# A change to a kernel

A Trainium2 kernel in raw Bass. Each change is traced through the code before it is run; then its result is given, and at the end why.

## The inputs

The reference program's inputs, by name, type and shape:

~~~text
x: float32 [1, 2048, 256]
ctx_1024: float32 [1, 1601, 256]
mask_1x1xSxS2_ik0: int32 [1, 1, 2048, 1601]
L0_attn_Wq: float32 [256, 256]
L0_attn_Wk: float32 [256, 256]
L0_attn_Wv: float32 [256, 256]
L0_attn_q_gamma: float32 [16]
L0_attn_q_beta: float32 [16]
L0_attn_k_gamma: float32 [16]
L0_attn_k_beta: float32 [16]
L0_attn_Wo: float32 [256, 256]
L0_attn_bo: float32 [256]
L0_xattn_Wq: float32 [256, 256]
L0_xattn_bq: float32 [256]
L0_xattn_Wk: float32 [256, 256]
L0_xattn_bk: float32 [256]
L0_xattn_Wv: float32 [256, 256]
L0_xattn_bv: float32 [256]
L0_xattn_Wo: float32 [256, 256]
L0_xattn_bo: float32 [256]
L0_ffn_weight: float32 [256, 256]
L0_ffn_bias: float32 [256]
L1_attn_w_attn: float32 [768, 256]
L1_attn_b_attn: float32 [768]
L1_attn_w_proj: float32 [256, 256]
L1_attn_b_proj: float32 [256]
L1_attn_w_fc: float32 [1024, 256]
L1_attn_b_fc: float32 [1024]
L1_attn_w_mlp_proj: float32 [256, 1024]
L1_attn_b_mlp_proj: float32 [256]
L1_xattn_q_w: float32 [256, 256]
L1_xattn_q_b: float32 [256]
L1_xattn_k_w: float32 [256, 256]
L1_xattn_k_b: float32 [256]
L1_xattn_v_w: float32 [256, 256]
L1_xattn_v_b: float32 [256]
L1_xattn_o_w: float32 [256, 256]
L1_xattn_o_b: float32 [256]
L1_ffn_gate_w: float32 [8, 256]
L1_ffn_gate_bias: float32 [8]
L1_ffn_w1: float32 [8, 512, 256]
L1_ffn_w2: float32 [8, 256, 512]
L1_ffn_w3: float32 [8, 512, 256]
L1_ffn_sw1: float32 [512, 256]
L1_ffn_sw2: float32 [256, 512]
L1_ffn_sw3: float32 [512, 256]
~~~

## The kernel

This version passes the check below. Parts that the changes do not touch are left out, as marked.

~~~python
from contextlib import ExitStack, contextmanager
import numpy as np
import concourse.bass as bass
from concourse import mybir
F32 = mybir.dt.float32
BF16 = mybir.dt.bfloat16
F32R = mybir.dt.float32r
I32 = mybir.dt.int32
I16 = mybir.dt.int16
FP8 = mybir.dt.float8e4
ALU = mybir.AluOpType
ACT = mybir.ActivationFunctionType
AX = mybir.AxisListType.X
RMAX = bass.bass_isa.ReduceOp.max
P = 128
S = 2048
S2 = 1601
D = 256
H = 16
HD = D // H
NT = S // P
NT2 = -(-S2 // P)
NC = D // P
CH = 512
HALF = S // 2
KQ = HD * 6
KM = KQ + 3
Q_SCALE = HD ** -0.5
FF = 4 * D
NE = 9
INTER = 512
# ... lines 32 to 38 stand in the diff
@contextmanager
def phase(nc):
    number = nc.next_id()
    turns = PHASES_SO_FAR[id(nc)] = PHASES_SO_FAR.get(id(nc), 0) + 1
    first = FIRST_SEMAPHORE + PHASE_SEMAPHORES * (turns % 2)
    sems = []
    def sem(name):
        assert len(sems) < PHASE_SEMAPHORES
        sems.append(nc.alloc_semaphore(name=f"{name}_{number}", num=first + len(sems)))
        return sems[-1]
# ... lines 49 to 52 left out
class Chain:
    def __init__(self, eng, sem, start=0):
        self.eng, self.sem, self.n = eng, sem, start
    def link(self, ins):
        self.n += 1
        ins.then_inc(self.sem, 1)
        self.eng.wait_ge(self.sem, self.n)
def load_phase(nc, e):
    with phase(nc) as sem:
        loaded = sem("loaded")
        with nc.Block() as block:
            @block.sync
            def _(sp):
# ... lines 66 to 68 left out
                for dst, src in pairs:
                    sp.dma_start(dst, src).then_inc(loaded, 16)
# ... lines 71 to 80 left out
def attention_phase(nc, e, keys, causal, masked, loads, query, key, value, ahead, projection, normed, eps, kept=None,
                    masks_ahead=False, select=False, later=(), prefetch=()):
# ... lines 83 to 86 left out
        for half in range(2):
# ... lines 88 to 90 left out
    ns = len(slots)
# ... lines 92 to 95 left out
    nu = len(units)
    pieces_max = max(u[1] for u in units) + 1
    M_BANKS, S_FIRST, O_BANK, P_SLOTS = 3, 3, 7, 4
# ... lines 99 to 112 left out
    before = {n: share[ring[i - 1]] if i else 0 for i, n in enumerate(ring)}
    early_units = share[ns - 1]
    with ExitStack() as held, phase(nc) as sem:
        number = nc.next_id()
        slots_memory = held.enter_context(nc.sbuf_tensor(f"parts_{number}", [P, SLOTS * 5 * CH // 2], F32))[:, :]
# ... lines 118 to 123 left out
        unit_ready, unit_used, parts_set = sem("unit_ready"), sem("unit_used"), sem("parts_set")
        s_ready, exp_done, pv_done = sem("s_ready"), sem("exp_done"), sem("pv_done")
        front_made, v_kept, v_shifted, o_copied = sem("front_made"), sem("v_kept"), sem("v_shifted"), sem("o_copied")
        loaded, high, rest_made, middle, low = (sem(n) for n in ("loaded", "high", "rest_made", "middle", "low"))
        stored = [sem(f"stored{i}") for i in range(SLOTS)]
        o_out = [sem(f"o_out{i}") for i in range(2)]
        later_in, pads_set = sem("later_in"), sem("pads_set")
        sums_in, rec_made, rec_out, scaled = sem("sums_in"), sem("rec_made"), sem("rec_out"), sem("scaled")
# ... lines 132 to 138 stand in the diff
        O_PS = e.ps[:, O_BANK, :]
        heads_out = [slots_memory[:, c * S:(c + 1) * S] for c in range(NC)]
# ... lines 141 to 157 stand in the diff
            return e.ps[:, first:first + 2, :].rearrange("p a b -> p (a b)")
        def front_bank(item):
            return e.ps[:, S_FIRST + place[item] % FRONT, :]
        def store(eng, i):
            job, dst, o, a, n = work[i]
            eng.wait_ge(high, i + 1)
            eng.wait_ge(middle, i + 1)
            eng.wait_ge(low, i + 1)
            eng.dma_start(dst[8 * o:8 * o + 8, :, :, a:a + n].rearrange("h d s t -> (h d) s t"),
                          parts[:, i % SLOTS, :, 0:n]).then_inc(stored[i % SLOTS], 16)
        def stored_until(eng, count):
            for j in range(SLOTS):
# ... lines 170 to 175 stand in the diff
                def load(h):
                    b = h % 3
                    if keys % P and h < 3:
                        sp.wait_ge(pads_set, b + 1)
                    if h >= 3:
                        sp.wait_ge(s_ready, (h - 2) * ns)
                    row = 0
                    for n in (3, 2, 1):
                        for i in range(n):
                            sp.dma_start(ks[b][row:row + HD, 0:keys], e.kd[h, :, 3 - n, 0:keys]).then_inc(stack_in[b], 16)
                            sp.dma_start(qs[b][row:row + HD, :], e.qd[h, :, i, :]).then_inc(stack_in[b], 16)
# ... lines 187 to 193 left out
                        sp.dma_start(e.md[2 * i:2 * i + 2].rearrange("s t (b c) -> b (s t) c", b=4),
                                     e.mturn[:, 32 * i:32 * i + 32]).then_inc(max_out, 16)
                    sp.wait_ge(max_out, 32 * (h + 1))
                    sp.dma_start(qs[b][KQ:KM, :], e.md[0:3].rearrange("s t c -> s (t c)")).then_inc(max_in, 16)
# ... lines 198 to 224 stand in the diff
                    sp.dma_start(dst, src).then_inc(ahead_in, 16)
                for i in range(0, len(work), 2):
                    store(sp, i)
                    if i == n_first + 2:
                        stored_until(sp, n_first)
# ... lines 230 to 242 stand in the diff
                        for dst, src in later[2 * h - 4:2 * h - 2]:
                            sp.dma_start(dst, src).then_inc(later_in, 16)
                    if h == 9:
# ... lines 246 to 259 stand in the diff
                if masks_ahead:
                    sp.wait_ge(mask_chain, NT + 2 * NT2)
                for dst, src in prefetch:
                    sp.dma_start(dst, src).then_inc(fetched, 16)
                if prefetch:
                    sp.wait_ge(fetched, 16 * len(prefetch))
            @block.gpsimd
            def _(pool):
# ... lines 268 to 270 left out
                if v_bias:
                    if loads:
                        pool.wait_ge(loaded, 16 * len(loads))
                    shift = e.bv_row.rearrange("p (h d) -> p h d", h=H)
                    for t, (a, n) in enumerate(k_tiles):
                        pool.wait_ge(v_kept, t + 1)
                        nc.gpsimd.tensor_tensor(e.values[0:n, t, :, 0:HD], e.values[0:n, t, :, 0:HD],
                                                shift[0:n], ALU.add).then_inc(v_shifted, 1)
                def add_bias(t):
                    nc.gpsimd.tensor_tensor(residual[:, t, :], e.x_nat[:, t, :], e.b_row, ALU.add).then_inc(biased, 1)
# ... lines 281 to 284 left out
                if masks_ahead:
# ... lines 286 to 288 left out
                    for t in range(NT):
# ... lines 290 to 294 left out
                        if t < NT2:
                            rows = min(P, S2 - t * P)
                            nc.gpsimd.dma_start(given[0:rows, 0:S], e.d["maskT"][t * P:t * P + rows, :]).then_inc(mask_in, 16)
# ... lines 298 to 302 left out
                if select:
                    for h in range(H):
                        for n, (kt, rows, half, first, diagonal, last) in enumerate(slots):
                            if diagonal:
                                pool.wait_ge(exp_done, h * ns + n + 1)
# ... lines 308 to 313 left out
            def _(act):
                def copy_out(h):
                    act.wait_ge(pv_done, (h + 1) * nk)
                    if h >= 2:
                        act.wait_ge(o_out[h % 2], 80 * (h // 2))
                    nc.scalar.activation(e.osb[h % 2], O_PS, ACT.Copy).then_inc(o_copied, 1)
                def cut_high(i):
                    (w, bias, src), dst, o, a, n = work[i]
                    act.wait_ge(front_made, place["cut", i] + 1)
                    if i >= SLOTS:
                        act.wait_ge(stored[i % SLOTS], 16 * (i // SLOTS))
                    nc.scalar.activation(parts[:, i % SLOTS, 0, 0:n], front_bank(("cut", i))[:, 0:n], ACT.Identity,
                                         bias=0.0 if bias is None else bias[:, o:o + 1]).then_inc(high, 1)
                def cut_middle(i):
                    n = work[i][-1]
                    act.wait_ge(rest_made, i + 1)
                    nc.scalar.activation(parts[:, i % SLOTS, 1, 0:n], rest[:, i % SLOTS, 0:n], ACT.Copy).then_inc(middle, 1)
                if loads:
                    act.wait_ge(loaded, 16 * len(loads))
                for kind, i in front:
# ... lines 334 to 339 left out
                    else:
# ... lines 341 to 343 left out
                        nc.scalar.activation(e.values[0:n, i, :, 0:HD], source, ACT.Copy).then_inc(v_kept, 1)
                for h in range(H):
                    for n, (kt, rows, half, first, diagonal, last) in enumerate(slots):
                        g = h * ns + n
# ... lines 348 to 351 left out
                        nc.scalar.activation(e.prob[tile % P_SLOTS][0:rows, half * HALF + first:(half + 1) * HALF],
                                             S_PS(g)[0:rows, first:HALF], ACT.Exp, scale=Q_SCALE).then_inc(exp_done, 1)
                        if n == 0 and h:
                            copy_out(h - 1)
# ... lines 356 to 372 stand in the diff
                        nc.scalar.activation(e.xT[:, 0, (g - 1) * CH:g * CH], e.ps[:, PAIR_BANKS[2 * g - 2], :], ACT.Copy)
                act.wait_ge(turned_back, 2 * g + 1)
                nc.scalar.activation(e.xT[:, 0, g * CH:(g + 1) * CH], e.ps[:, PAIR_BANKS[2 * g], :], ACT.Copy)
            @block.tensor
            def _(pe):
# ... lines 378 to 399 left out
                def unit(h, u):
# ... lines 401 to 404 left out
                    if g >= M_BANKS:
                        pe.wait_ge(unit_used, g - M_BANKS + 1)
# ... lines 407 to 415 left out
                def scores(h, n):
                    kt, rows, half, first, diagonal, _ = slots[n]
# ... lines 418 to 442 left out
                def product(h, n):
                    kt, rows, _, _, _, _ = slots[n]
                    tile = h * nk + kt
                    pe.wait_ge(exp_done, h * ns + n + 1)
# ... lines 447 to 451 left out
                    for j in range(4):
# ... lines 453 to 456 left out
                        last = nc.tensor.matmul(O_PS[quarter(j, HD + 1), b0 * P:CH], e.values[0:rows, kt, h, :],
                                                weights[0:rows, b0:4, j, :], start=(kt == 0), stop=end)
                    last.then_inc(pv_done, 1)
                def open_totals(t):
                    bank = e.ps[:, PAIR_BANKS[t // 2], :]
                    nc.tensor.matmul(bank, e.ident, residual[:, t:t + 2, :].rearrange("p t c -> p (t c)"), start=True, stop=False)
# ... lines 463 to 473 stand in the diff
                        bank = e.ps[:, PAIR_BANKS[2 * g + c], :]
                        for i in range(4):
                            last = nc.tensor.transpose(bank[:, i * P:(i + 1) * P], normed[:, 4 * g + i, c * P:(c + 1) * P], e.ident)
                        last.then_inc(turned_back, 1)
                for kind, i in front:
                    if loads and (kind, i) == front[len(work) if work[0][0][0] is None else 0]:
                        pe.wait_ge(loaded, 16 * len(loads))
                    made(kind, i)
                for u in range(nu):
# ... lines 483 to 489 left out
                pe.wait_ge(parts_set, 4)
# ... lines 491 to 493 left out
                for h in range(H):
                    for n in range(ns):
                        if n + 2 < ns:
                            scores(h, n + 2)
                        elif h + 1 < H:
                            scores(h + 1, n + 2 - ns)
                        turned = h + (1 if n <= turn else 2)
                        now = range(before[n], share[n]) if turned < H else range(0)
                        middle = -(-len(now) // 2)
                        for u in now[:middle]:
                            unit(turned, u)
                        if slots[n][5]:
# ... lines 506 to 540 stand in the diff
                    (w, bias, src), dst, o, a, n = work[i]
                    bank = front_bank(("cut", i))[:, 0:n]
                    dve.wait_ge(high, i + 1)
                    if i >= SLOTS:
                        dve.wait_ge(low, i - SLOTS + 1)
                    if bias is None:
                        nc.vector.tensor_tensor(rest[:, i % SLOTS, 0:n], bank, parts[:, i % SLOTS, 0, 0:n],
# ... lines 548 to 552 left out
                def cut_low(i):
                    n = work[i][-1]
                    dve.wait_ge(middle, i + 1)
                    nc.vector.tensor_tensor(parts[:, i % SLOTS, 2, 0:n], rest[:, i % SLOTS, 0:n],
                                            parts[:, i % SLOTS, 1, 0:n], ALU.subtract).then_inc(low, 1)
                def unit(h, u):
# ... lines 559 to 561 left out
                    src = e.ps[:, g % M_BANKS, 0:w]
                    dst = e.mpart[h % 2][:, t, piece:piece + 1]
                    if masked:
                        if g >= 4:
                            dve.wait_ge(unit_used, g - 3)
                        nc.vector.tensor_tensor_reduce(out=e.scrap[:, g % 4, 0:w], in0=src, in1=e.mask_add[:, t, a:a + w],
                                                       scale=1.0, scalar=-3.0e38, op0=ALU.add, op1=ALU.max,
                                                       accum_out=dst).then_inc(unit_used, 1)
                    else:
                        nc.vector.tensor_reduce(dst, src, AX, ALU.max).then_inc(unit_used, 1)
                def finish_max(h, step):
                    high, middle, low = (e.mneg[:, i * NT:(i + 1) * NT] for i in range(3))
                    if step == 0:
                        dve.wait_ge(unit_used, (h + 1) * nu)
# ... lines 576 to 580 left out
                    elif step == 2:
                        made = nc.vector.scalar_tensor_tensor(out=e.mrest, in0=e.mfin, scalar=-1.0, in1=high,
# ... lines 583 to 585 left out
                    elif step == 4:
                        made = nc.vector.tensor_tensor(low, e.mrest, middle, ALU.subtract)
                    elif step == 5:
                        if h:
                            dve.wait_ge(max_out, 32 * h)
                        made = nc.vector.transpose(e.mturn, e.mneg)
                    made.then_inc(max_chain, 1)
                def invert(c):
                    dve.wait_ge(sums_in, 16 * (c + 1))
# ... lines 595 to 604 stand in the diff
                    turn = e.scrap_last[:, b * P:(b + 1) * P]
                    nc.vector.reciprocal(turn, e.ps[:, 0, chunks[b]]).then_inc(inverted, 1)
                    dve.wait_ge(inverted, b + 1)
                    nc.vector.tensor_tensor(of_O[:, chunks[b]], of_O[:, chunks[b]], turn, ALU.mult).then_inc(last_scaled, 1)
# ... lines 609 to 615 stand in the diff
                    last.then_inc(measured, 1)
                def centre_of(g):
                    four = slice(4 * g, 4 * g + 4)
                    dve.wait_ge(rooted, g + 2)
                    nc.vector.reciprocal(e.rstd[:, four], e.std[:, four]).then_inc(centre, 1)
                    dve.wait_ge(centre, 2 * g + 1)
                    nc.vector.scalar_tensor_tensor(out=shift[:, four], in0=e.mv[:, four, 0], scalar=-1.0, in1=e.rstd[:, four],
                                                   op0=ALU.mult, op1=ALU.mult).then_inc(centre, 1)
# ... lines 624 to 638 left out
                for m in e.mpart:
                    nc.vector.memset(m, -3.0e38).then_inc(parts_set, 1)
                nc.vector.memset(e.values[:, :, :, HD], 1.0).then_inc(parts_set, 1)
                nc.vector.memset(e.mneg[:, 3 * NT:], 0.0)
                nc.vector.memset(O_PS, 0.0).then_inc(parts_set, 1)
                dve.wait_ge(parts_set, 4)
                for u in range(nu):
                    unit(0, u)
                for h in range(1, H):
                    for u in range(nu):
                        if u < MAX_STEPS:
# ... lines 650 to 679 stand in the diff
    G = 4
    N = G * 2 * H
    groups = NT // G
    with phase(nc) as sem:
        loaded, made, centred, squared, spread, rooted, inverse, scaled = (sem(n) for n in (
            "loaded", "made", "centred", "squared", "spread", "rooted", "inverse", "scaled"))
        x_in = sem("x_in")
        chain_sem, pool_sem, spread_tables = sem("chain"), sem("pool_chain"), sem("spread_tables")
        with nc.Block() as block:
# ... lines 689 to 696 left out
            def rows(tile):
                return tile.rearrange("p (r d) -> p r d", d=HD)
            @block.sync
            def _(sp):
                for dst, src in loads[:2]:
                    sp.dma_start(dst, src.rearrange("(k p) o -> p k o", p=P)).then_inc(loaded, 16)
                for dst, src in loads[2:]:
                    sp.dma_start(dst, src).then_inc(loaded, 16)
                for dst, name in small:
                    sp.dma_start(dst, e.d[name].partition_broadcast(P)).then_inc(loaded, 16)
                sp.dma_start(e.x_nat, e.d["x"].rearrange("(t p) c -> p t c", p=P)).then_inc(x_in, 16)
# ... lines 708 to 721 left out
            def _(act):
                for g in range(groups):
# ... lines 724 to 728 left out
                    nc.scalar.activation(e.r_std[g % 2], e.r_var[g % 2], ACT.Sqrt, bias=e.eps5, scale=1.0 / HD).then_inc(rooted, 1)
            @block.gpsimd
            def _(pool):
                chain = Chain(pool, pool_sem)
                for g in range(groups):
# ... lines 734 to 740 left out
                    nc.gpsimd.tensor_tensor(four, four, e.beta.unsqueeze(1).broadcast_to([P, G, 2 * D]), ALU.add).then_inc(scaled, 1)
            @block.vector
            def _(dve):
# ... lines 744 to 749 left out
                def norm(g):
# ... lines 751 to 753 left out
                    nc.vector.scalar_tensor_tensor(out=rows(e.r_xc[g % 2]), in0=e.r_sum[g % 2].unsqueeze(2).broadcast_to([P, N, HD]),
                                                   scalar=-1.0 / HD, in1=ps, op0=ALU.mult, op1=ALU.add).then_inc(centred, 1)
# ... lines 756 to 758 left out
                    nc.vector.tensor_reduce(e.r_var[g % 2], rows(e.r_sq[g % 2]), AX, ALU.add).then_inc(spread, 1)
                    dve.wait_ge(rooted, g + 1)
                    nc.vector.reciprocal(e.r_inv[g % 2], e.r_std[g % 2]).then_inc(inverse, 1)
                def rotate(g):
                    dve.wait_ge(scaled, g + 1)
# ... lines 764 to 782 left out
def output_phase(nc, e, loads, products, addend, bias_row, total, normed, eps, scale=None, turn=True, prefetch=()):
    with phase(nc) as sem:
        loaded, made, used, biased = sem("loaded"), sem("made"), sem("used"), sem("biased")
        measured, rooted, chain_sem = sem("measured"), sem("rooted"), sem("chain")
        normed_sem, turned, fetched = sem("normed"), sem("turned"), sem("fetched")
        groups = [(c, g) for g in range(NT // 4) for c in range(NC)] if turn else []
        with nc.Block() as block:
# ... lines 790 to 794 left out
            def _(sp):
# ... lines 796 to 799 left out
                if prefetch:
                    sp.wait_ge(fetched, 16 * len(prefetch))
# ... lines 802 to 861 left out
def fp8_phase(nc, e):
    with phase(nc) as sem:
        amax, chain_sem, reduced = sem("amax"), sem("chain"), sem("reduced")
        piece_done, piece_steps = [sem(f"piece_done{k}") for k in range(2)], [0, 0]
        with nc.Block() as block:
# ... lines 867 to 874 left out
            def _(dve):
# ... lines 876 to 886 left out
                for pair in range(0, len(jobs), 2):
                    two = []
# ... lines 889 to 905 left out
def mlp_phase(nc, e):
    nf = FF // P
    with phase(nc) as sem:
        up_ready, act_done, down_ready, added = (sem(n) for n in ("up_ready", "act_done", "down_ready", "added"))
# ... lines 910 to 955 left out
def moe_phase(nc, e):
# ... lines 957 to 961 left out
    with phase(nc) as sem, nc.sbuf_tensor(f"w2_{nc.next_id()}", [P, E * ni * D], F32) as w2_memory, \
            nc.sbuf_tensor(f"shared_h_{nc.next_id()}", [P, ni * CH], F32) as h_memory:
# ... lines 964 to 968 left out
        rows_set, columns_set, summed, listed = sem("rows_set"), sem("columns_set"), sem("summed"), sem("listed")
# ... lines 970 to 977 left out
        measured, rooted, shifted, normed_sem, stored = (sem(n) for n in ("measured", "rooted", "shifted", "normed", "stored"))
# ... lines 979 to 988 left out
        def out_bank(i):
            return e.ps[:, 6 + i % 2, 0:D]
        def shared_bank(g):
            return e.ps[:, 4 + g % 3, 0:D]
        with nc.Block() as block:
# ... lines 994 to 1044 left out
            def _(pe):
# ... lines 1046 to 1111 left out
                def start_of(i, which):
                    at = which * PAIR_TILES + i
# ... lines 1114 to 1196 left out
            def _(dve):
                chain = Chain(dve, chain_sem)
                def gate_step(n):
# ... lines 1200 to 1247 left out
                    elif n <= 6:
                        half = slice((n - 5) * NT, (n - 4) * NT)
# ... lines 1250 to 1253 left out
                    elif n == 7:
                        dve.wait_ge(summed, 1)
                        chain.link(nc.vector.tensor_copy(e.token_rows, token_sums[:, PAIR_TILES:]))
                        nc.vector.scalar_tensor_tensor(out=e.token_of, in0=token_sums[:, 0:PAIR_TILES], scalar=float(P),
                                                       in1=e.token_rows, op0=ALU.mult, op1=ALU.add).then_inc(listed, 1)
# ... lines 1259 to 1272 left out
                def gated(c, i):
# ... lines 1274 to 1277 left out
                    nc.vector.tensor_tensor(shared_h[c % 2][:, i, :], e.gated_s[k % 2], b_bank(k), ALU.mult).then_inc(h_made, 1)
                def add(c, t):
                    g = c * 4 + t
                    dve.wait_ge(y_ready, g + 1)
                    nc.vector.tensor_tensor(e.cn[:, g, :], shared_bank(g), e.x_nat[:, g, :], ALU.add).then_inc(y_added, 1)
                def keep_out(i):
# ... lines 1284 to 1286 left out
                    nc.vector.tensor_copy(e.pair_y[i % 2], out_bank(i)).then_inc(out_kept, 1)
# ... lines 1288 to 1308 left out
                for i in range(PAIR_TILES + 1):
                    if i < PAIR_TILES:
# ... lines 1311 to 1314 left out
                        nc.vector.tensor_tensor(e.pair_h[i % 2], e.gated_s[i % 2], b_bank(i), ALU.mult).then_inc(pair_h, 1)
# ... lines 1316 to 1328 left out
                def normalise(g):
# ... lines 1330 to 1332 left out
                    for t in range(4 * g, 4 * g + 4):
                        nc.vector.tensor_scalar(e.x_nat[:, t, :], e.cn[:, t, :], e.mv[:, t, 0:1], e.rstd[:, t:t + 1],
                                                ALU.subtract, ALU.mult).then_inc(normed_sem, 1)
# ... lines 1336 to 1348 left out
def build(nc, dram, out):
    e = Env()
    e.d, e.out = dram, out
    with ExitStack() as ctx, ExitStack() as early:
        def sb(name, cols, dt=F32, rows=P, until=ctx):
            return until.enter_context(nc.sbuf_tensor(name, [rows, cols], dt))[:, :]
# ... lines 1355 to 1359 left out
        e.sd, e.rd = dr("sums", (H, S), F32), dr("sums_inverse", (H, S), F32)
# ... lines 1361 to 1364 left out
        e.x_nat = natural(sb("x_nat", NT * D))
        e.xT = halves(sb("xT", NC * S))
        e.cn = natural(sb("cn", NT * D))
# ... lines 1368 to 1371 left out
        e.ident = sb("ident", P)
        e.ident16, e.big16 = sb("ident16", P, BF16), sb("big16", P, BF16)
        e.upper16, e.lower16 = sb("upper16", P, BF16), sb("lower16", P, BF16)
        e.b_row = sb("b_row", D)
        e.bv_row = sb("bv_row", D)
        bcol = sb("bcol", 4)
        e.bq_col, e.bk_col = bcol[:, 0:2], bcol[:, 2:4]
        e.mpart = [sb(f"mpart{i}", NT * 4).rearrange("p (t i) -> p t i", i=4) for i in range(2)]
        e.ones_row = sb("ones_row", P, F32, 1)
        e.mfin = sb("mfin", NT)
        e.mneg, e.mturn, e.mrest = sb("mneg", 4 * NT, BF16), sb("mturn", 4 * NT, BF16), sb("mrest", NT)
        e.scrap_last = e.osb[0]
# ... lines 1384 to 1390 stand in the diff
        e.qscale, e.descale, e.descale2 = small[:, 8:10], small[:, 10:12], small[:, 12:13]
        e.ps = ctx.enter_context(nc.psum_tensor("ps", [P, 8, CH], F32))
        e.pair_weight = sb("pair_weight", 2 * NT)
        e.pair_place = sb("pair_place", 2 * NT, I32)
        e.token_of = sb("token_of", PAIR_TILES, I32)
        e.tile_start = sb("tile_start", 2 * PAIR_TILES, I32, 1)
        arena = sb("arena", 19500, until=early)
        wbuf = sb("wbuf", 4 * 2 * D, until=early)
# ... lines 1399 to 1404 left out
        at = NT * S2 // 2
# ... lines 1406 to 1433 left out
        e.middle = natural(take(NT * D))
# ... lines 1435 to 1487 left out
        def mat(dst, name):
            return dst, d[name].rearrange("(k p) o -> p k o", p=P)
        def row(dst, name):
            return dst, d[name].partition_broadcast(P)
# ... lines 1492 to 1499 left out
        first_cross = ["L0_xattn_" + n for n in ("Wq", "bq", "Wk", "bk", "Wv", "bv", "Wo", "bo")]
        second_cross = ["L1_xattn_" + n for n in ("q_w", "q_b", "k_w", "k_b", "v_w", "v_b", "o_w", "o_b")]
        def cross_weights(names):
            wq, bq, wk, bk, wv, bv = names[:6]
            return [(e.ctxT, d["ctxT"].rearrange("(k p) t -> p k t", p=P)), mat(wq_a, wq), mat(wk_a, wk),
                    col(e.bq_col, bq), col(e.bk_col, bk), mat(e.w_v, wv), row(e.bv_row, bv)]
        def cross(names, masked, later=(), prefetch=()):
# ... lines 1507 to 1518 stand in the diff
        w, b = d["L1_attn_w_attn"], d["L1_attn_b_attn"]
        output_phase(nc, e, [], quantised, e.x_nat, e.b_row, e.x_nat, e.x_nat, e.eps5, scale=e.descale2,
                     turn=False,
                     prefetch=[(e.w_a, w[:, 0:2 * D].rearrange("(k p) o -> p k o", p=P)),
                               (e.bq_col, d["L1_attn_b_attn_col"][:, 0:NC]),
                               (e.bk_col, d["L1_attn_b_attn_col"][:, NC:2 * NC]),
                               (e.w_v, w[:, 2 * D:3 * D].rearrange("(k p) o -> p k o", p=P)),
                               (e.bv_row, b[2 * D:3 * D].partition_broadcast(P))])
# ... lines 1527 to 1533 stand in the diff
        output_phase(nc, e, [], None, None, None, e.x_nat, e.x_nat, e.eps5, prefetch=cross_weights(second_cross))
        cross(second_cross, False, later=expert_loads())
        moe_phase(nc, e)
_TRANSPOSED = ["L0_attn_Wq", "L0_attn_Wk", "L0_attn_Wv", "L0_attn_Wo", "L0_xattn_Wq", "L0_xattn_Wk",
               "L0_xattn_Wv", "L0_xattn_Wo", "L0_ffn_weight", "L1_attn_w_attn", "L1_attn_w_proj",
               "L1_attn_w_fc", "L1_attn_w_mlp_proj", "L1_ffn_gate_w"]
_PLAIN = ["L0_attn_q_gamma", "L0_attn_q_beta", "L0_attn_k_gamma", "L0_attn_k_beta", "L0_attn_bo",
          "L0_xattn_bv", "L0_xattn_bo", "L0_ffn_bias", "L1_attn_b_attn",
          "L1_attn_b_proj", "L1_attn_b_mlp_proj", "L1_xattn_q_w", "L1_xattn_k_w", "L1_xattn_v_w", "L1_xattn_v_b", "L1_xattn_o_w", "L1_xattn_o_b",
          "L1_ffn_gate_bias"]
_COLUMNS = ["L0_xattn_bq", "L0_xattn_bk", "L1_attn_b_attn", "L1_attn_b_fc", "L1_xattn_q_b", "L1_xattn_k_b"]
def constants():
    f = np.float32
    rows, cols = np.arange(P)[:, None], np.arange(P)[None, :]
# ... lines 1548 to 1576 left out
        both = np.concatenate([a["L1_ffn_" + name], a["L1_ffn_s" + name][None]])
# ... lines 1578 to 1586 left out
~~~

## The check

Each version is built for the chip and then run in the instruction-level simulator with its race detector on. The run must end, and the outputs must be finite and agree with the reference within bounds. A version can fail by a data race, a semaphore race, a deadlock, NaN or inf, wrong values, a read of memory that it has not written, or a refusal by the build. The simulator fills memory that was never written with NaN and refuses most reads of bytes that still belong to an earlier tile. The race detector takes semaphore waits and drains, with what follows from them, as order. Queue order serves between TensorE's matmuls and transposes, except in the row-tile case below; on another engine it does not order a compute instruction's write after an earlier compute instruction's read, whatever the distance. It also counts as data races, when nothing orders them, two engines on one PSUM bank and 32-partition quadrant, reads included; two matmuls from different row tiles of one tiling mode into one bank and quadrant; and two Pool instructions in which different Q7 cores both read or both write the same 16 partitions, the cores being counted from each operand's start partition. A wait on an engine's compute instruction covers its earlier compute instructions. Most reads of SBUF or PSUM bytes last written under another tensor's name are refused, padding included.

## Change 1, to the kernel above

~~~diff
--- before.py
+++ after.py
@@ -32,7 +32,7 @@
 MASKED = -float(2 ** 30)
 SLOTS = 4
 PAIR_TILES = (2 * S + (NE - 1) * (P - 1)) // P
-FIRST_SEMAPHORE, PHASE_SEMAPHORES = 146, 54
+FIRST_SEMAPHORE, PHASE_SEMAPHORES = 142, 56
 PHASES_SO_FAR = {}
 def tiles(n, w):
     return [(a, min(w, n - a)) for a in range(0, n, w)]
@@ -132,7 +132,8 @@
         rec_in = [sem(f"rec_in{c}") for c in range(NC)]
         biased, o_weights_in, sums_spread, inverted = sem("biased"), sem("o_weights_in"), sem("sums_spread"), sem("inverted")
         last_scaled, summed, measured, rooted = sem("last_scaled"), sem("summed"), sem("measured"), sem("rooted")
-        cleared, centre, normed_sem, counted = sem("cleared"), sem("centre"), sem("normed"), sem("counted")
+        last_in = [sem(f"last_in{i}") for i in range(2)]
+        centre, normed_sem, counted, added = (sem(n) for n in ("centre", "normed", "counted", "added"))
         turned_back, fetched = sem("turned_back"), sem("fetched")
         ahead_in, mask_in, mask_chain, selected = sem("ahead_in"), sem("mask_in"), sem("mask_chain"), sem("selected")
         v_weights, v_source, v_bias = value
@@ -141,17 +142,18 @@
         at = NC * S
         w_out = slots_memory[:, at:at + NC * D].rearrange("p (k n) -> p k n", k=NC)
         at += NC * D
-        sums = [slots_memory[:, at + c * P:at + c * P + w] for c, w in enumerate((P, P - HD))]
-        last_row, shift = sums[0], slots_memory[:, SLOTS * 5 * CH // 2 - NT:]
+        sums = [slots_memory[:, at + c * P:at + c * P + P] for c in range(NC)]
+        last_row, shift = sums[0], e.shift
         rec = [stacks[1 + c].bitcast(F32) for c in range(NC)]
-        w_last = rec[0][:, 0:4 * D].rearrange("p (j n) -> p j n", j=4)
         rows_of, heads_of = (P, P - HD), (slice(0, 8), slice(8, H - 1))
         residual = e.x_nat if kept is None else kept
         PAIR_BANKS = (1, 2, 3, 4, 5, 6, O_BANK, 0)
-        EARLY_PAIRS = 2
+        OPENED = 4
         of_O = e.osb[(H - 1) % 2]
         def out_bank(t):
             return e.ps[:, PAIR_BANKS[t // 2], (t % 2) * D:(t % 2) * D + D]
+        def total(t):
+            return out_bank(t) if t < 2 * OPENED else residual[:, t, :]
         MAX_STEPS = 6
         def S_PS(g):
             first = S_FIRST + 2 * (g % 2)
@@ -170,6 +172,13 @@
                 eng.wait_ge(stored[j], 16 * len(range(j, count, SLOTS)))
         def quarter(j, rows=32):
             return slice(32 * j, 32 * j + rows)
+        def place_last(eng, half, some):
+            eng.wait_ge(last_scaled, 2 * half + 2)
+            eng.wait_ge(scaled, 2 * NC)
+            two = slice(2 * half, 2 * half + 2)
+            for j in some:
+                eng.dma_start(heads_out[1][7:P:8, :].rearrange("d (b j c) -> d b j c", j=4, c=P)[:, two, j, :],
+                              of_O[quarter(j, HD), :].rearrange("d (b c) -> d b c", c=P)[:, two, :]).then_inc(last_in[half], 16)
         with nc.Block() as block:
             @block.sync
             def _(sp):
@@ -198,27 +207,28 @@
                 def keep_out(h):
                     sp.wait_ge(o_copied, h + 1)
                     src = e.osb[h % 2]
-                    row = h % 8 * HD
-                    for j in range(4):
-                        sp.dma_start(heads_out[h // 8][row:row + HD, :].rearrange("d (b j c) -> d b j c", j=4, c=P)[:, :, j, :],
-                                     src[quarter(j, HD), :].rearrange("d (b c) -> d b c", c=P)).then_inc(o_out[h % 2], 16)
                     sp.dma_start(e.sd[h].rearrange("(b j c) -> j b c", j=4, c=P),
                                  src[HD:P:32, :].rearrange("j (b c) -> j b c", c=P)).then_inc(o_out[h % 2], 16)
+                    for j in range(4):
+                        sp.dma_start(heads_out[h // 8][h % 8:P:8, :].rearrange("d (b j c) -> d b j c", j=4, c=P)[:, :, j, :],
+                                     src[quarter(j, HD), :].rearrange("d (b c) -> d b c", c=P)).then_inc(o_out[h % 2], 16)
                 def heads_stored(count):
                     for b in range(2):
                         sp.wait_ge(o_out[b], 80 * len(range(b, count, 2)))
                 def load_sums(c):
                     heads_stored(heads_of[c].stop)
-                    sp.dma_start(sums[c], e.sd[heads_of[c]].rearrange("h s -> (h s)").rearrange("(p n) -> p n", p=P)).then_inc(sums_in, 16)
+                    if c:
+                        sp.wait_ge(parts_set, 5)
+                    sp.dma_start(sums[c][0:rows_of[c]], e.sd[heads_of[c]].rearrange("h (a n) -> (h a) n", n=P)).then_inc(sums_in, 16)
                 def store_inverse(c):
                     sp.wait_ge(rec_made, c + 1)
-                    sp.dma_start(e.rd[heads_of[c]].rearrange("h s -> (h s)").rearrange("(p n) -> p n", p=P), sums[c]).then_inc(rec_out, 16)
+                    sp.dma_start(e.rd[8 * c:8 * c + 8].rearrange("h (a n) -> (h a) n", n=P), sums[c]).then_inc(rec_out, 16)
                 def load_inverse(c):
                     sp.wait_ge(rec_out, 16 * (c + 1))
                     sp.wait_ge(s_ready, (14 + c) * ns)
                     for a in range(0, S, HALF):
-                        src = e.rd[heads_of[c], a:a + HALF].unsqueeze(1).broadcast_to([rows_of[c] // HD, HD, HALF])
-                        sp.dma_start(rec[c][0:rows_of[c], a:a + HALF], src).then_inc(rec_in[c], 16)
+                        src = e.rd[8 * c:8 * c + 8, a:a + HALF].unsqueeze(0).broadcast_to([HD, 8, HALF])
+                        sp.dma_start(rec[c][:, a:a + HALF], src).then_inc(rec_in[c], 16)
                 for dst, src in loads:
                     sp.dma_start(dst, src).then_inc(loaded, 16)
                 for dst, src in ahead:
@@ -230,13 +240,16 @@
                         load(0)
                 stored_until(sp, len(work))
                 load(1)
-                sp.dma_start(w_out, projection).then_inc(o_weights_in, 16)
+                for c in range(NC):
+                    sp.dma_start(w_out[:, c, :], projection[c * P:(c + 1) * P].rearrange("(h d) o -> d h o", d=HD)).then_inc(o_weights_in, 16)
                 place_max(0)
                 for h in range(H):
                     if h + 2 < H:
                         load(h + 2)
                     if h:
                         keep_out(h - 1)
+                    if h == 14:
+                        load_inverse(0)
                     if h + 1 < H:
                         place_max(h + 1)
                     if h >= 2:
@@ -246,14 +259,11 @@
                         load_sums(0)
                     elif h == 11:
                         store_inverse(0)
-                    elif h == 14:
-                        load_inverse(0)
                 load_sums(1)
                 store_inverse(1)
                 load_inverse(1)
-                sp.wait_ge(cleared, 1)
-                for j in range(4):
-                    sp.dma_start(w_last[quarter(j, HD), j, :], projection[P - HD:P, 1, :]).then_inc(o_weights_in, 16)
+                for half in range(2):
+                    place_last(sp, half, (0, 1))
                 sp.wait_ge(later_in, 16 * len(later))
                 sp.wait_ge(ahead_in, 16 * len(ahead))
                 sp.wait_ge(pv_done, H * nk)
@@ -356,17 +366,19 @@
                 copy_out(H - 1)
                 nc.scalar.activation(e.std, e.eps5.broadcast_to([P, NT]), ACT.Sqrt).then_inc(rooted, 1)
                 act.wait_ge(rooted, 1)
+                for half in range(2):
+                    place_last(act, half, (2, 3))
                 for g in range(NT // 4):
                     four = slice(4 * g, 4 * g + 4)
                     act.wait_ge(measured, g + 1)
                     nc.scalar.activation(e.std[:, four], e.mv[:, four, 1], ACT.Sqrt, bias=eps).then_inc(rooted, 1)
-                    if kept is not None:
+                    if kept is not None and g < OPENED // 2:
                         for t in range(4 * g, 4 * g + 4, 2):
                             both = e.ps[:, PAIR_BANKS[t // 2], :].rearrange("p (t c) -> p t c", t=2)
                             nc.scalar.activation(kept[:, t:t + 2, :], both, ACT.Copy)
                     act.wait_ge(centre, 2 * g + 2)
-                    for t in range(4 * g, 4 * g + 4):
-                        nc.scalar.activation(normed[:, t, :], out_bank(t), ACT.Identity, scale=e.rstd[:, t:t + 1],
+                    for t in range(4 * g, 4 * g + (4 if g < 3 else 2)):
+                        nc.scalar.activation(normed[:, t, :], total(t), ACT.Identity, scale=e.rstd[:, t:t + 1],
                                              bias=shift[:, t:t + 1]).then_inc(normed_sem, 1)
                     if g:
                         act.wait_ge(turned_back, 2 * g - 1)
@@ -463,11 +475,9 @@
                     for i in range(2):
                         add_heads(t + i, 0)
                 def add_heads(t, c):
-                    if c and t == 0:
-                        pe.wait_ge(scaled, 2 * NC)
-                    rows = rows_of[c]
-                    nc.tensor.matmul(out_bank(t), heads_out[c][0:rows, t * P:(t + 1) * P], w_out[0:rows, c, :],
-                                     start=False, stop=False)
+                    opens, closes = t >= 2 * OPENED and c == 0, c == NC - 1 and (t >= 2 * OPENED or t % 2 == 1)
+                    return nc.tensor.matmul(out_bank(t), heads_out[c][:, t * P:(t + 1) * P], w_out[:, c, :],
+                                            start=opens, stop=closes)
                 def turn_back(g):
                     pe.wait_ge(normed_sem, 4 * g + 4)
                     for c in range(NC):
@@ -506,35 +516,31 @@
                             product(h, n)
                         for u in now[middle:]:
                             unit(turned, u)
-                        if h == H - 1 and n == ns - 4:
-                            pe.wait_ge(o_weights_in, 16)
-                            pe.wait_ge(biased, NT)
-                            pe.wait_ge(unit_used, H * nu)
-                            pe.wait_ge(scaled, NC)
-                            for t in range(0, 2 * EARLY_PAIRS, 2):
-                                open_totals(t)
-                for t in range(2 * EARLY_PAIRS):
-                    add_heads(t, 1)
-                pe.wait_ge(o_weights_in, 80)
+                pe.wait_ge(o_weights_in, 16 * NC)
+                pe.wait_ge(biased, NT)
+                pe.wait_ge(unit_used, H * nu)
+                pe.wait_ge(scaled, NC)
+                open_totals(0)
                 pe.wait_ge(o_copied, H)
+                pe.wait_ge(parts_set, 6)
                 nc.tensor.matmul(e.ps[:, 0, :], last_row, of_O, start=True, stop=True).then_inc(sums_spread, 1)
                 pe.wait_ge(exp_done, H * ns)
-                for b in range(4):
-                    for t in range(4 * b, 4 * b + 4, 2):
-                        if t >= 2 * EARLY_PAIRS:
-                            if t == NT - 2:
-                                pe.wait_ge(inverted, 4)
-                            open_totals(t)
-                            add_heads(t, 1)
-                            add_heads(t + 1, 1)
-                    pe.wait_ge(last_scaled, b + 1)
-                    for j in range(4):
-                        t = 4 * b + j
-                        nc.tensor.matmul(out_bank(t), of_O[:, b * P:(b + 1) * P], w_last[:, j, :],
-                                         start=False, stop=(t % 2 == 1)).then_inc(summed, 1)
-                    if b:
-                        turn_back(b - 1)
-                turn_back(3)
+                for t in range(2, 2 * OPENED, 2):
+                    open_totals(t)
+                pe.wait_ge(scaled, 2 * NC)
+                pe.wait_ge(last_in[0], 16 * 4)
+                for t in range(2 * OPENED):
+                    add_heads(t, 1).then_inc(summed, 1)
+                pe.wait_ge(last_in[1], 16 * 4)
+                for t in range(2 * OPENED, NT):
+                    if t == NT - 2:
+                        pe.wait_ge(inverted, 4)
+                    add_heads(t, 0)
+                    add_heads(t, 1).then_inc(summed, 1)
+                    if t == NT - 4:
+                        turn_back(0)
+                for g in range(1, 4):
+                    turn_back(g)
             @block.vector
             def _(dve):
                 def cut_rest(i):
@@ -595,10 +601,9 @@
                     nc.vector.reciprocal(sums[c], sums[c]).then_inc(rec_made, 1)
                 def scale(c):
                     dve.wait_ge(rec_in[c], 16 * NC)
-                    rows = rows_of[c]
                     for a in range(0, S, HALF):
-                        nc.vector.tensor_tensor(heads_out[c][0:rows, a:a + HALF], heads_out[c][0:rows, a:a + HALF],
-                                                rec[c][0:rows, a:a + HALF], ALU.mult).then_inc(scaled, 1)
+                        nc.vector.tensor_tensor(heads_out[c][:, a:a + HALF], heads_out[c][:, a:a + HALF],
+                                                rec[c][:, a:a + HALF], ALU.mult).then_inc(scaled, 1)
                 def invert_last(b):
                     if b == 0:
                         dve.wait_ge(sums_spread, 1)
@@ -609,7 +614,10 @@
                 def measure(g):
                     for t in range(4 * g, 4 * g + 4):
                         dve.wait_ge(summed, t - t % 2 + 2)
-                        nc.vector.bn_stats(e.stats[:, t, :], out_bank(t)).then_inc(counted, 1)
+                        if t >= 2 * OPENED:
+                            nc.vector.tensor_tensor(total(t), out_bank(t), residual[:, t, :], ALU.add).then_inc(added, 1)
+                            dve.wait_ge(added, t - 2 * OPENED + 1)
+                        nc.vector.bn_stats(e.stats[:, t, :], total(t)).then_inc(counted, 1)
                     for t in range(4 * g, 4 * g + 4):
                         dve.wait_ge(counted, t + 1)
                         last = nc.vector.bn_aggr(e.mv[:, t, :], e.stats[:, t, :])
@@ -650,30 +658,31 @@
                             finish_max(h - 1, u)
                         unit(h, u)
                         if h == 12 and u == MAX_STEPS:
+                            nc.vector.memset(sums[1], 1.0).then_inc(parts_set, 1)
                             invert(0)
                 for step in range(MAX_STEPS):
                     finish_max(H - 1, step)
                 scale(0)
-                dve.wait_ge(scaled, NC)
-                nc.vector.memset(rec[0][:, 0:4 * D], 0.0).then_inc(cleared, 1)
                 nc.vector.tensor_copy(last_row.rearrange("p (j r) -> p j r", j=4),
-                                      e.ident.rearrange("p (j r) -> p j r", j=4)[:, :, HD:HD + 1].broadcast_to([P, 4, P // 4]))
+                                      e.ident.rearrange("p (j r) -> p j r", j=4)[:, :, HD:HD + 1].broadcast_to([P, 4, P // 4])).then_inc(parts_set, 1)
                 invert(1)
                 scale(1)
                 chunks = [slice(b * P, (b + 1) * P) for b in range(4)]
-                invert_last(0)
-                invert_last(1)
+                for b in range(4):
+                    invert_last(b)
                 measure(0)
-                invert_last(2)
                 centre_of(0)
                 measure(1)
-                invert_last(3)
                 centre_of(1)
                 measure(2)
                 centre_of(2)
                 keep_turned(0)
                 measure(3)
                 centre_of(3)
+                for t in range(NT - 2, NT):
+                    dve.wait_ge(centre, 8)
+                    nc.vector.tensor_scalar(normed[:, t, :], total(t), e.rstd[:, t:t + 1], shift[:, t:t + 1],
+                                            ALU.mult, ALU.add).then_inc(normed_sem, 1)
                 for g in range(1, 4):
                     keep_turned(g)
 def rope_phase(nc, e):
@@ -1384,7 +1393,7 @@
         e.scrap = sb("scrap", 4 * CH, BF16).rearrange("p (s n) -> p s n", s=4)
         e.stats = sb("stats", NT * 6).rearrange("p (t s) -> p t s", s=6)
         e.mv = sb("mv", NT * 2).rearrange("p (t s) -> p t s", s=2)
-        e.std, e.rstd = sb("std", NT), sb("rstd", NT)
+        e.std, e.rstd, e.shift = sb("std", NT), sb("rstd", NT), sb("shift", NT)
         small = sb("small", 16)
         e.eps5, e.eps10 = small[:, 0:1], small[:, 1:2]
         e.amax, e.amax_all = small[:, 2:4], small[:, 4:6]
@@ -1507,12 +1516,12 @@
             wo, bo = names[6:]
             attention_phase(nc, e, S2, False, masked, [],
                             (wq_a, e.bq_col, e.xT), (wk_a, e.bk_col, e.ctxT), (e.w_v, e.ctxT, True),
-                            [row(e.b_row, bo)], mat(None, wo)[1], e.x_nat, e.eps5, later=later, prefetch=prefetch)
+                            [row(e.b_row, bo)], d[wo], e.x_nat, e.eps5, later=later, prefetch=prefetch)
         load_phase(nc, e)
         rope_phase(nc, e)
         attention_phase(nc, e, S, True, False, [mat(e.w_v, "L0_attn_Wv")],
                         (None, None, e.qkn[:, :, 0:D]), (None, None, e.qkn[:, :, D:2 * D]), (e.w_v, e.xT, False),
-                        [row(e.b_row, "L0_attn_bo")], mat(None, "L0_attn_Wo")[1], e.x_nat, e.eps5, masks_ahead=True,
+                        [row(e.b_row, "L0_attn_bo")], d["L0_attn_Wo"], e.x_nat, e.eps5, masks_ahead=True,
                         prefetch=cross_weights(first_cross))
         cross(first_cross, True, prefetch=[mat(wq_a, "L0_ffn_weight"), row(e.b_row, "L0_ffn_bias")])
         fp8_phase(nc, e)
@@ -1527,7 +1536,7 @@
         output_phase(nc, e, [], None, None, None, e.x_nat, e.cn, e.eps10)
         attention_phase(nc, e, S, True, False, [],
                         (wq_a, e.bq_col, e.xT), (wk_a, e.bk_col, e.xT), (e.w_v, e.xT, True),
-                        [row(e.b_row, "L1_attn_b_proj")], mat(None, "L1_attn_w_proj")[1], e.cn, e.eps10, kept=e.middle,
+                        [row(e.b_row, "L1_attn_b_proj")], d["L1_attn_w_proj"], e.cn, e.eps10, kept=e.middle,
                         select=True, prefetch=[mat(e.w_fc, "L1_attn_w_fc"), mat(e.w_mp, "L1_attn_w_mlp_proj"),
                                                col(e.b_fc, "L1_attn_b_fc"), row(e.b_row, "L1_attn_b_mlp_proj")])
         mlp_phase(nc, e)
~~~

### Trace

1. Hunks in order.
- Semaphores: first 142, 56 per phase.
- `cleared` goes; `last_in[0..1]` and `added` come.
- `sums[c]` both 128 wide; `shift` moves to `e.shift`; `w_last` goes; `OPENED = 4`; `total(t)` is PSUM for t<8, `residual` after.
- `place_last`: DMAs `of_O` into `heads_out[1][7:P:8]`.
- `keep_out` rows `h % 8:P:8`; `load_sums`, `store_inverse`, `load_inverse` reshaped, all 128 rows.
- `w_out` in two DMAs; `load_inverse(0)` before `place_max(15)`; SP ends with `place_last(sp, ·, (0, 1))`.
- ACT: `place_last(act, ·, (2, 3))`; `kept` copy for g<2; tiles 14, 15 not normalised.
- PE: `add_heads` gets start/stop; new tail.
- DVE: `scale` on 128 rows; add in `measure`; memset of `sums[1]`; `last_row` copy increments `parts_set`; tiles 14, 15 normalised.
- `e.shift` allocated (64 bytes per partition); projection passed raw.

2. Semaphores. Net +2 names, budget +2. The highest number is 142+56+55 = 253, as before (146+54+53), below 256. Whether 142..145 are free depends on the builder and is not shown.

3. Counts. `parts_set`: 2 `mpart` + values + `O_PS` = 4, memset = 5, copy = 6, matching both new waits. `o_out` stays 5 DMAs × 16 = 80. `o_weights_in` ends at 32 = `16 * NC`. `last_in[half]`: 2 DMAs from SP + 2 from ACT = 64. `summed` reaches 16; `added` is waited at t−7, 1..8. No shortfall.

4. Layout. Row d·8 + h%8 holds dimension d of head h. `w_out` source "d h o" gives partition d·8+h the weight row h·16+d. `rec` source `[HD, 8, HALF]` gives the same partition `rd[8c+h]`. `sums[c]` partition h·16+a holds 128 tokens; `sums[1]` loads 112 rows, and rows 112..127 keep the memset 1.0, so `rd[15]` = 1. Consistent. The step of 8 partitions lies in dim 0 of DMA operands only.

5. Does `scale(1)` read unwritten bytes? Rows 7, 15, …, 127 of `heads_out[1]` (head 15) have no `keep_out`: SP runs `keep_out(0..14)`. `heads_out[1]` is columns 2048..4095 of `slots_memory`, 5120 wide. The shape `parts[:, slot, 0..2]` in bf16 plus `rest` in fp32 totals 4·5·512/2 = 5120, so the front stage probably wrote these bytes under the same tensor name; lines 118–123 are left out. Stale bf16 pairs read as fp32 are multiplied by 1.0, then overwritten by `place_last` after `wait_ge(scaled, 2 * NC)`. No fault is shown.

6. Memset of `sums[1]` (columns 4736..4863) at h=12: the area last served the front stage, whose DVE reads lie before `dve.wait_ge(parts_set, 4)`, a wait on a later DVE instruction. SP's load waits `parts_set` 5. `load_inverse(0)` at h=14 waits `s_ready` 14·ns, which depends on no later SP work. No cycle.

7. `place_last`. half 0 waits `last_scaled` 2, covering columns 0..255 of `of_O`; half 1 waits 4. PE waits 64 before the c=1 matmuls of tiles 0..7, then 8..15. b=0,1 are tokens 0..1023, tiles 0..7. Closed by `pe.wait_ge(last_in[0], 64)`.

8. `open_totals(0)` writes bank 1 after `unit_used` H·nu. Bank 0 is written after `parts_set` 6. Banks 2, 3, 4 open after `exp_done`. Tiles 12, 13 use bank 7 after `o_copied` 16; tile 14 uses bank 0 after `inverted` 4.

9. Two `start=True` in one bank, tiles 8..15. Order: (8,c0,start), (8,c1), (9,c0,start), (9,c1). The Trainium skill, "PSUM — Partial Sum Buffer", says `first_mm` clears bits, not data; tile 8 is complete before tile 9 opens. DVE waits `summed` t−t%2+2, so it reads after both tiles. Values hold.

10. `turn_back` banks: `PAIR_BANKS[2g+c]`. g=0 writes banks 1, 2 after `normed_sem` 4, ACT's own reads of tiles 0..3; DVE's `bn_stats` precede through `measured` and `centre`. g=1 writes banks 3, 4 likewise. g=2 writes banks 5, 6; their DVE adds precede `centre` 6, which ACT waits before raising `normed_sem` to 12. `turn_back(0)` at t=12 needs only `summed` 4 and ACT work, so no deadlock.

11. `normed_sem` now has two producers. ACT gives 4+4+4+2 = 14; DVE gives 2 for tiles 14, 15. PE waits 4, 8, 12, 16. The wait for 16 needs all increments. Can a DVE increment help meet 12 early? DVE's increments follow `dve.wait_ge(centre, 8)`, after `centre_of(3)`, which waits `rooted` g+2 = 5.

12. `rooted` on ACT: the first Sqrt gives 1; g=0..3 give 2..5. Value 5 comes from the Sqrt of g=3, issued after the four normalisations of g=2 (increments 9..12). The check states that a wait on an engine's compute instruction covers its earlier compute instructions, so DVE's increments come after ACT's twelfth. Waits 4, 8, 12 are met by ACT alone. An alternative remains: PE may execute its wait for 12 late, after DVE's increments, but the threshold was crossed by a fixed increment. The suspicion closes on `dve.wait_ge(rooted, g + 2)`.

13. In-place add. `total(t)` = `residual[:, t]` for t≥8, one PSUM input, legal. `biased` is covered through PE's wait and `summed`. `bn_stats` waits `added`. Normalising in place when `normed` is `x_nat`: ACT's write follows `centre`, after `counted`. DVE's tiles 14, 15: `measure(3)` waits `counted` 16; `rstd` and `shift` are covered by `centre` 8. With `kept`, `residual` is `e.middle`, so the add supplies tiles 8..15 of `kept`.

14. `e.xT` and `keep_turned`: ACT copies c=0 banks, DVE presumably c=1 banks (lines left out); `keep_turned(0)` sits before `measure(3)` and needs `turned_back` 2, issued at t=12 without waiting on `measure(3)`. `turn_back(3)` writes banks 7, 0 after `normed_sem` 16, which follows DVE's adds 12..15.

15. `e.shift` is written by `centre_of` under its own name before any read. `e.scrap_last` is `e.osb[0]`, overwritten by `invert_last`; its DMA readers (head 14) end before `heads_stored(15)`, carried through `sums_in`. The sums row of `of_O` scales to 1 and is not placed. `last_row` overwrites `sums[0]` after `scale(0)`'s wait on `rec_in[0]`, which follows `rec_out` 16.

16. Removed waits: `cleared` and `dve.wait_ge(scaled, NC)` guarded only the `rec[0]` memset, also removed. PE's c=1 reads keep `scaled` 4.

17. Weighing. No printed line gives a certain fault. Possible ones, ranked: `scale(1)` meeting unwritten or NaN-like bytes in head 15's rows (layout lines left out; in cross phases short pieces could leave gaps, though query pieces are full), the mixed producers of `normed_sem`, the lower semaphore numbers. The riskiest new synchronised access is `place_last` writing over rows that `scale(1)` reads and writes, closed by `eng.wait_ge(scaled, 2 * NC)`; the `normed_sem` mix is closed by the `rooted` wait. The forecast is a pass.

Verdict before the run: it passes the check (chance of passing: 62 in 100).

### Result

The version passed the check. It also gave the right result on a Trainium2 chip.

## Why change 1 passed

A near version failed with a data race:

~~~text
PsumBankConflict: PSUM bank conflict (core 0): DVE READ(ps) and the earlier PE WRITE(ps) both use PSUM bank 5, partitions 0-31, and nothing orders them: the earlier instruction is PE instruction #8249 and engine DVE is only synchronized with PE instructions through #8247.
Prior Instruction I-11904 :  PE Matmult out=[dt.float32@ps_set+2816:[[4096, 128], [1, 256]]] in=[dt.float32@parts_304_set+4352:[[5120, 128], [1, 256]], dt.float32@parts_304_set+3200:[[5120, 128], [1, 128]]] start_tensor_calc=False stop_tensor_calc=True tile_size=(128, 128) tile_position=(0, 0)  update:S[summed_303]++1
[cut]
~~~

From that version to this one:

~~~diff
--- before.py
+++ after.py
@@ -614,8 +614,6 @@
                 def measure(g):
                     for t in range(4 * g, 4 * g + 4):
-                        if t < 2 * OPENED:
-                            dve.wait_ge(summed, t - t % 2 + 2)
-                        else:
-                            dve.wait_ge(summed, t + 1)
+                        dve.wait_ge(summed, t - t % 2 + 2)
+                        if t >= 2 * OPENED:
                             nc.vector.tensor_tensor(total(t), out_bank(t), residual[:, t, :], ALU.add).then_inc(added, 1)
                             dve.wait_ge(added, t - 2 * OPENED + 1)
~~~

The weakest place is the tail, where tiles 8..15 go two to a PSUM bank and VectorE adds `out_bank(t)` to `residual`. The rule comes from the Trainium skill, "PSUM — Partial Sum Buffer": two engines on one bank and quadrant collide even at disjoint columns. The check and the message apply the same rule. The guarding line stood before the change: `dve.wait_ge(summed, t - t % 2 + 2)` holds both tiles of a pair until the odd tile's last matmul completes.

The near version waited `summed` at `t + 1` for t ≥ 8. The named matmul writes `ps_set+2816` = 5·512+256, the second half of bank 5 = `PAIR_BANKS[4]`, so tile 9. Its inputs are 4352 = 4096+256, `w_out[:, 1, :]`, and 3200 = 2048+9·128, `heads_out[1]`. It is `add_heads(9, 1)`, #8249. VectorE was synchronized only through #8247, two instructions earlier, which fits `add_heads(8, 1)` raising `summed` to 9. The reader is cut from the message; it is likely tile 8's `tensor_tensor` add on columns 0..255. The passing version waits for 10 there.

The near version on a chip: not run; the skill page describes a `PSUM_COLLISION` error and wrong reads.

The trace in hindsight. Step 9 decided it: "DVE waits `summed` t−t%2+2, so it reads after both tiles". It argued values rather than bank collision, and step 17 did not rank this access.

Step 10 is false in "needs only `summed` 4 and ACT work": `normed_sem` 4 also needs VectorE's `measure(0)` and `centre_of(0)` (`centre` 2), and `place_last` needs `last_scaled` 4. The no-deadlock conclusion stands. Step 1 is false in "all 128 rows" for `load_sums`: `sums[c][0:rows_of[c]]` loads 112 rows when c is 1, as step 4 says. Step 16 omitted the removed `pe.wait_ge(last_scaled, b + 1)`, now carried by `place_last` and `last_in`.

Steps 2, 5, 6 and 14 rested on left-out lines or guesses. The pass settles, for the check, semaphores 142..145, `scale(1)` over head 15's rows, and the two producers of `normed_sem`.

To carry over. When two output tiles share a PSUM bank and quadrant and a change adds or moves a VectorE or ScalarE read of one, check that its wait counts the last matmul into the whole bank that is not itself ordered after the read, not only into its own columns.
